# A change to a kernel

A Trainium2 kernel in raw Bass. Each change is traced through the code before it is run; then its result is given, and at the end why.

## The inputs

From the reference program:

~~~python
kernel_name = 'mk_metaformer_d1_conv_nchw256_r4_5e6be4'
~~~

The reference program's inputs, by name, type and shape:

~~~text
x: float32 [8, 64, 16, 16]
L0_conv_w_qkv: float32 [192, 64]
L0_conv_w_dw: float32 [192, 1, 5, 5]
L0_conv_w_pw: float32 [24, 8, 8]
L0_conv_w_proj: float32 [64, 128]
L0_conv_bn_gamma: float32 [64]
L0_conv_bn_beta: float32 [64]
L0_conv_bn_mean: float32 [64]
L0_conv_bn_var: float32 [64]
L0_ffn_Wg: float32 [64, 8]
L0_ffn_bg: float32 [8]
L0_ffn_W1: float32 [8, 64, 256]
L0_ffn_b1: float32 [8, 256]
L0_ffn_W2: float32 [8, 256, 64]
L0_ffn_b2: float32 [8, 64]
~~~

## The kernel

This version passes the check below. Parts that the changes do not touch are left out, as marked.

~~~python
from contextlib import ExitStack
import concourse.bass as bass
from concourse import mybir
import numpy as np
F32 = mybir.dt.float32
F32R = mybir.dt.float32r
ALU = mybir.AluOpType
ACT = mybir.ActivationFunctionType
AX = mybir.AxisListType
B, C, H, W = 8, 64, 16, 16
N = H * W
G, I = 24, 8
QKV = G * I
DY = DX = 5
PAD = DY // 2
HEADS = 16
HD = HEADS * I
HH = HD // 2
KW = HH + 1
NW = HD + HEADS
E, HID, KC = 8, 256, 2
PAIRS = B // 2
TILES = 4
PT = TILES * 128
GM = 32
GZ = GM * (PAIRS - 1)
GW = 2 * GZ + GM
LN_C_EPS, LN_T_EPS, BN_EPS, ATT_EPS = 1e-6, 1e-5, 1e-5, 1e-15
C_CENTER, C_ONES = 0, 128
C_IDENT = C_ONES + 2
C_HEAD = C_IDENT + 128
C_PAR = C_HEAD + HEADS
C_IOTA = C_PAR + 2
C_END = C_IOTA + E
SELW = (2 * W - 1) * I
LOW = 64
def constants():
    c = np.zeros((128, C_END), np.float32)
    p = np.arange(128)
    half = p // C
    same = half[:, None] == half[None, :]
    c[:, C_CENTER:C_CENTER + 128] = np.eye(128) - same / C
    c[:, C_ONES:C_ONES + 2] = (half[:, None] == np.arange(2)) / C
    c[:, C_IDENT:C_IDENT + 128] = np.eye(128)
    c[:, C_HEAD:C_HEAD + HEADS] = (p // I)[:, None] == np.arange(HEADS)
    c[:, C_PAR:C_PAR + 2] = ((p // H) % 2)[:, None] == np.arange(2)
    c[:, C_IOTA:C_IOTA + E] = np.arange(E)
    s = np.zeros((DX, I, 2 * W - 1, I), np.float32)
    for dx in range(DX):
        for i in range(I):
            s[dx, i, dx - PAD + W - 1, i] = 1
    both = np.zeros((LOW + DX * I, SELW), np.float32)
    both[0:DX * I] = both[LOW:] = s.reshape(DX * I, SELW)
    return c, both
def build(nc, x, w_qkv, w_dw, w_pw, w_proj, vectors, wg, w1, b1, w2, b2, consts, select, out):
    ctx = ExitStack()
    with ctx:
        def sb(name, shape, dt=F32):
            return ctx.enter_context(nc.sbuf_tensor(name, shape, dt))
        def sem(name):
            return ctx.enter_context(nc.semaphore(name))
        X = sb("X", [128, 4 * N])
        CST = sb("CST", [128, C_END])
        SELF = sb("SELF", [LOW + DX * I, SELW])
        WDF = sb("WDF", [LOW + DX * I, G * DY])
        PW = sb("PW", [128, G, I])
        WQ = sb("WQ", [128, 2 * QKV])
        WP = sb("WP", [128, C])
        VEC = sb("VEC", [128, 4 * C + E])
        WG = sb("WG", [128, GW])
# ... lines 71 to 74 left out
        INV = sb("INV", [128, 2, C])
        BIAS = sb("BIAS", [128, C])
        HALF = sb("HALF", [128, C])
        EULER = sb("EULER", [128, 16])
        EPS1 = sb("EPS1", [128, 1])
        WPS = sb("WPS", [128, 2, C])
        WPM = sb("WPM", [128, 1])
        SEL = sb("SEL", [LOW + DX * I, SELW], F32R)
        WD = sb("WD", [LOW + DX * I, G * DY], F32R)
        WGH, WGL = sb("WGH", [128, GW], F32R), sb("WGL", [128, GW], F32R)
        W1H, W1L = sb("W1H", [128, E * HID], F32R), sb("W1L", [128, E * HID], F32R)
        RS = sb("RS", [128, G, DY, W])
        BAND = sb("BAND", [128, G * DY * 128])
        XC = sb("XC", [128, 4 * N])
        SQ = sb("SQ", [128, 4 * N])
        DEV1 = sb("DEV1", [128, 16])
        NWT = sb("NWT", [128, 3, 16])
        R1 = sb("R1", [128, 8, 2])
        MS = sb("MS", [128, 16, 3 * HD])
        QP = sb("QP", [128, G, H * B])
        XB = sb("XB", [128, 2, 16, C])
        XBM = sb("XBM", [128, 16])
        SQ2 = sb("SQ2", [128, 2, TILES, C + 1])
        KR = sb("KR", [128, PAIRS, 4, HD])
        VM = sb("VM", [128, PAIRS, 2, 4, 2, KW])
        KV = sb("KV", [128, 2, 2, NW])
        DEN = sb("DEN", [128, 2, TILES, HEADS])
        SM = sb("SM", [128, PAIRS, 2, TILES])
        XS = sb("XS", [128, PAIRS, PT], F32R)
        PLACE = sb("PLACE", [128, 16, E], mybir.dt.uint32)
        GAP = sb("GAP", [128, 5, 16])
        WDN = sb("WDN", [128, PAIRS, 2, 2, E])
        band = BAND[:, :].rearrange("p (g d m) -> p g d m", g=G, d=DY)
        taken = [0]
        def late(*dims):
            first = taken[0]
            taken[0] += int(np.prod(dims))
            assert taken[0] <= G * DY * 128
            names = " ".join("abcde"[:len(dims)])
            return BAND[:, first:taken[0]].rearrange(f"p ({names}) -> p {names}", **dict(zip("abcde", dims)))
        HRING = 4
        hidden = late(HRING, PT)
        QT = late(2, 2, N)
        ATT = late(2, TILES, HD)
        ATTT = late(2, PT)
        X2 = late(8, 2, C)
        XC2 = late(2, TILES, C)
        XN = late(2, TILES, C)
        XHL = late(2, TILES, 2, C)
        LOGITS = late(16, E)
        LARGEST = late(16, E)
        ONEHOT = late(2, 16, E)
        WB = late(2, E, N)
        WIDE = late(E // 2, 2, 2, 2, C)
        outs = XC[:, :].rearrange("p (s n) -> p s n", s=PAIRS)
        GATES = SQ[:, 0:PT]
        WY = SQ[:, PT:PT + 2 * N].rearrange("p (k n) -> p k n", k=2)
        CEN = CST[:, C_CENTER:C_CENTER + 128]
        ONES = CST[:, C_ONES:C_ONES + 2]
        IDT = CST[:, C_IDENT:C_IDENT + 128]
        PAR = CST[:, C_PAR:C_PAR + 2]
        PS = ctx.enter_context(nc.psum_tensor("PS", [128, 8, 512], F32))
        SOFTMAX_PARTS = slice(0, TILES), slice(TILES, PAIRS * TILES)
        CENTER_BANKS, VAR_BANK = (0, 1), 6
        RS_BANK0 = 3
        QKV_RING = (7, 0, 1, 2)
        XT_BANKS = (3, 4)
        CONV_RING = (5, 6, 7, 0)
        LAST_Q_BANK = 1
        CHAIN_BANK = (6, 0, 2, 4)
        Y_BANK0 = 0
        H_RING = (6, 7)
        MISC = (4, 5)
        MISC_USES = 1 + E // 2
        MISC_SLOT = (6, 7, 9, 9, 10, 11, 13, 14, 15, 16, 18, 19, 20, 21, 21, 23, 24, 24, 26, 29)
        x_in, centre_in = [sem("x_in_0"), sem("x_in_1")], sem("centre_in")
        cst_in, sel_in, pw_in, wq_in = sem("cst_in"), sem("sel_in"), sem("pw_in"), sem("wq_in")
        vec_in, w1_in, w2_in = sem("vec_in"), sem("w1_in"), sem("w2_in")
        b1_in, b2_in, wp_in = sem("b1_in"), sem("b2_in"), sem("wp_in")
        wq_zero, wg_zero = sem("wq_zero"), sem("wg_zero")
        pads_set = sem("pads_set")
        sel_high, wd_split = sem("sel_high"), sem("wd_split")
        rs_ready, rs_copied, rs_copied_v = sem("rs_ready"), sem("rs_copied"), sem("rs_copied_v")
        centred, xc_ready, sq_ready = sem("centred"), sem("xc_ready"), sem("sq_ready")
        var_ready, dev1_ready, r1_ready = sem("var_ready"), sem("dev1_ready"), sem("r1_ready")
        qkv_ready, scaled_v, scaled_s = sem("qkv_ready"), sem("scaled_v"), sem("scaled_s")
        qp_first, qp_ready = sem("qp_first"), sem("qp_ready")
        band_v, band_s = sem("band_v"), sem("band_s")
        conv_ready, conv_moved = sem("conv_ready"), sem("conv_moved")
        xt_ready, xb_ready = sem("xt_ready"), sem("xb_ready")
        bn_guarded, inv_ready, wps_ready = sem("bn_guarded"), sem("inv_ready"), sem("wps_ready")
        w_high, w_low = sem("w_high"), sem("w_low")
        ones_set, k_ready, v_ready, v_more = sem("ones_set"), sem("k_ready"), sem("v_ready"), sem("v_more")
# ... lines 168 to 172 left out
        A_KV, A_NUM, A_ATTT, A_XT = 1, 2, 3, 4
        B_QT, B_NUM, B_PROJ = 1, 2, 3
# ... lines 175 to 178 left out
        h_ready, gelu_done, w2_done, y_read = sem("h_ready"), sem("gelu_done"), sem("w2_done"), sem("y_read")
        out_ready, stored = sem("out_ready"), sem("stored")
        v_chain = sem("v_chain")
        def by_pixel(k):
            return PS[:, CENTER_BANKS[k], :].rearrange("p (t q r) -> p r q t", q=4, r=4)
        def pair_tokens(t, k):
            return t[:, 512 * k:512 * k + 512].rearrange("p (r q t) -> p r q t", q=4, r=4)
        def qkv_heads(j, h):
            pair, xr = divmod(j, 4)
            return (MS[:, 4 * (2 * h + pair) + xr, 0:3 * HD].rearrange("p (q h i) -> p h q i", q=3, i=I)[:, 0:8],
                    PS[:, QKV_RING[j % 4], QKV * h:QKV * h + QKV].rearrange("p (h q i) -> p h q i", q=3, i=I))
        def head(h):
            return MS[:, :, :].rearrange("p j (q h i) -> p h q j i", q=3, i=I)[:, h]
        def misc_parts(n):
            s, use = divmod(n, MISC_USES)
            if use == 0:
                return outs[:, s, :], PS[:, MISC[n % 2], 0:N]
            return (WB[:, s % 2, 2 * use - 2:2 * use, :].rearrange("p e n -> p (e n)"), PS[:, MISC[n % 2], :])
        def quarter_rs(k):
            return (RS[:, :, :, 4 * k:4 * k + 4].rearrange("p g d x -> p (g d) x"),
                    PS[:, RS_BANK0 + k, 0:480].rearrange("p (x m) -> p m x", x=4))
        def masked_v(s, half, b):
            return (VM[:, s, half, :, b, 0:HH], MS[:, 4 * s:4 * s + 4, 2 * HD + HH * half:2 * HD + HH * half + HH],
                    PAR[:, b:b + 1])
        def y_bank(s, e):
            return Y_BANK0 if s == PAIRS - 1 and e == E - 1 else Y_BANK0 + e // 2
        def widened(s, ep):
            return (WIDE[:, ep].rearrange("p e h b c -> p e (h b) c"),
                    WDN[:, s, :, :, 2 * ep:2 * ep + 2].rearrange("p h b e -> p e (h b)").unsqueeze(3)
                    .broadcast_to([128, 2, 4, C]))
        def band_factors(g):
            return (band[:, g].rearrange("p d (x o) -> p (d x) o", o=I),
                    RS[:, g].rearrange("p d x -> p (d x)").unsqueeze(2).broadcast_to([128, DY * W, I]),
                    PW[:, g, :].unsqueeze(1).broadcast_to([128, DY * W, I]))
        block = ctx.enter_context(nc.Block())
        @block.sync
        def _(sp):
            sp.dma_start(X[:, 0:2 * N], x[:, 0:2 * N]).then_inc(x_in[0], 16)
            sp.dma_start(X[:, 2 * N:4 * N], x[:, 2 * N:4 * N]).then_inc(x_in[1], 16)
            sp.wait_ge(wq_zero, 1)
            for h in range(2):
                sp.dma_start(WQ[C * h:C * h + C, QKV * h:QKV * h + QKV], w_qkv).then_inc(wq_in, 16)
            sp.dma_start(CST[:, C_IDENT:C_END], consts[:, C_IDENT:C_END]).then_inc(cst_in, 16)
            sp.dma_start(VEC[:, :], vectors.unsqueeze(0).broadcast_to([128, 4 * C + E])).then_inc(vec_in, 16)
            sp.dma_start(PW[:, :, :].rearrange("p g o -> p (g o)"),
                         w_pw.unsqueeze(0).broadcast_to([W, I, QKV])).then_inc(pw_in, 16)
            sp.dma_start(WP[:, :], w_proj).then_inc(wp_in, 16)
            sp.wait_ge(wg_zero, 1)
            for h in range(2):
                sp.dma_start(WG[C * h:C * h + C, GZ:GZ + E], wg).then_inc(w1_in, 16)
                sp.dma_start(W1[C * h:C * h + C, :].rearrange("c (e n) -> c e n", e=E),
                             w1.rearrange("e c n -> c e n")).then_inc(w1_in, 16)
            sp.dma_start(W2[:, :, :].rearrange("p k c -> p (k c)"), w2).then_inc(w2_in, 16)
            sp.dma_start(B1[:, :], b1).then_inc(b1_in, 16)
            for h in range(2):
                sp.dma_start(B2[C * h:C * h + C, :], b2).then_inc(b2_in, 16)
            for s in range(PAIRS):
                sp.wait_ge(out_ready, s + 1)
                sp.dma_start(out[2 * s:2 * s + 2].rearrange("b c y x -> (b c) (y x)"), outs[:, s, :]).then_inc(stored, 16)
            sp.wait_ge(stored, 16 * PAIRS)
        @block.gpsimd
        def _(pool):
            pool.memset(WQ[:, :], 0.0).then_inc(wq_zero, 1)
            pool.memset(WG[:, :], 0.0).then_inc(wg_zero, 1)
            pool.memset(EPS1[:, :], LN_C_EPS).then_inc(pads_set, 1)
            pool.memset(HALF[:, :], -0.5).then_inc(pads_set, 1)
            pool.memset(EULER[:, :], float(np.e)).then_inc(pads_set, 1)
            pool.memset(SQ2[:, :, :, C:C + 1], LN_T_EPS).then_inc(pads_set, 1)
            pool.memset(KV[:, :, :, :], 0.0).then_inc(pads_set, 1)
            pool.wait_ge(pads_set, 5)
            pool.wait_ge(cst_in, 16)
            pool.tensor_copy(VM[:, :, :, :, :, HH].rearrange("p s h r b -> p (s h r) b"),
                             PAR.unsqueeze(1).broadcast_to([128, 8 * PAIRS, 2])).then_inc(ones_set, 1)
            pool.wait_ge(vec_in, 16)
            pool.tensor_scalar(INV[:, 0, :], VEC[:, 3 * C:4 * C], BN_EPS, None, ALU.add).then_inc(bn_guarded, 1)
            pool.wait_ge(bn_guarded, 1)
            pool.tensor_tensor(INV[:, 1, 0:C // 2], INV[:, 0, 0:C // 2], HALF[:, 0:C // 2], ALU.pow).then_inc(inv_ready, 1)
            pool.tensor_tensor(INV[:, 1, C // 2:C], INV[:, 0, C // 2:C], HALF[:, C // 2:C], ALU.pow).then_inc(inv_ready, 1)
            pool.wait_ge(conv_moved, 8)
            for s in range(1, PAIRS):
                for b in range(2):
                    pool.tensor_scalar(*masked_v(s, 1, b), None, ALU.mult).then_inc(v_more, 1)
            for s in range(PAIRS):
                pool.wait_ge(v2_ready, s + 1)
                pool.tensor_tensor(SM[:, s, 1, :], SM[:, s, 0, :], HALF[:, 0:TILES], ALU.pow).then_inc(r2_ready, 1)
            for part, tiles in enumerate(SOFTMAX_PARTS):
                pool.wait_ge(gap_ready, part + 1)
                pool.tensor_tensor(GAP[:, 1, tiles], EULER[:, tiles], GAP[:, 0, tiles], ALU.pow).then_inc(exp_ready, 1)
            pool.wait_ge(wdn_ready, 4)
            pool.wait_ge(wide_ready, E // 2)
            for s in range(1, PAIRS):
                for ep in range(E // 2):
                    pool.wait_ge(misc_ready, MISC_USES * (s - 1) + 2 + ep)
                    pool.tensor_copy(*widened(s, ep)).then_inc(wide_ready, 1)
        @block.scalar
        def _(act):
            act.dma_start(CST[:, 0:C_IDENT], consts[:, 0:C_IDENT]).then_inc(centre_in, 16)
            act.dma_start(WDF[:, :], w_dw).then_inc(sel_in, 16)
            act.dma_start(SELF[:, :], select).then_inc(sel_in, 16)
            act.preload_act_table(ACT.Sqrt)
            act.wait_ge(sel_in, 32)
            act.activation(SEL[:, :], SELF[:, :], ACT.Copy).then_inc(sel_high, 1)
            for k in range(2):
                act.wait_ge(xc_ready, k + 1)
                act.activation(SQ[:, 512 * k:512 * k + 512], XC[:, 512 * k:512 * k + 512], ACT.Square).then_inc(sq_ready, 1)
            act.wait_ge(var_ready, 1)
            act.wait_ge(pads_set, 5)
            act.activation(DEV1[:, :], PS[:, VAR_BANK, 0:16], ACT.Sqrt, bias=EPS1[:, :]).then_inc(dev1_ready, 1)
            act.wait_ge(r1_ready, 1)
            def scale_qkv(j):
                act.wait_ge(qkv_ready, j + 1)
                for h in range(2):
                    to, of = qkv_heads(j, h)
                    i = act.activation(to, of, ACT.Copy, scale=R1[:, j, h:h + 1])
                i.then_inc(scaled_s, 1)
            def copy_rs(k):
                act.wait_ge(rs_ready, k + 1)
                act.activation(*quarter_rs(k), ACT.Copy).then_inc(rs_copied, 1)
            scale_qkv(1)
            scale_qkv(3)
            copy_rs(0)
            copy_rs(2)
            scale_qkv(5)
            scale_qkv(7)
            def bands(g):
                for o in range(I):
                    i = act.activation(band[:, g].rearrange("p d (x o) -> p o (d x)", o=I)[:, o],
                                       RS[:, g].rearrange("p d x -> p (d x)"), ACT.Copy, scale=PW[:, g, o:o + 1])
                i.then_inc(band_s, 1)
            def split_high():
                act.preload_act_table(ACT.Gelu)
                act.wait_ge(w1_in, 64)
                act.activation(W1H[:, :], W1[:, :], ACT.Copy).then_inc(w_high, 1)
                act.activation(WGH[:, :], WG[:, :], ACT.Copy).then_inc(w_high, 1)
            def relu_k(s, half):
                act.activation(KR[:, s, :, HH * half:HH * half + HH],
                               MS[:, 4 * s:4 * s + 4, HD + HH * half:HD + HH * half + HH], ACT.Relu).then_inc(k_ready, 1)
            def first_heads(s):
                relu_k(s, 0)
                for b in range(2):
                    to, of, one = masked_v(s, 0, b)
                    act.activation(to, of, ACT.Copy, scale=one)
            act.wait_ge(rs_copied, 2)
            act.wait_ge(rs_copied_v, 2)
            act.wait_ge(pw_in, 16)
            bands(2)
            bands(5)
            bands(8)
            act.wait_ge(scaled_v, 4)
            act.wait_ge(scaled_s, 4)
            act.wait_ge(cst_in, 16)
            first_heads(0)
            bands(11)
# ... lines 332 to 350 left out
            def copy_attt(s):
                act.wait_ge(a_filled[s], A_ATTT)
                if s >= 2:
                    act.wait_ge(b_filled[s - 2], B_PROJ)
                act.activation(ATTT[:, s % 2, :], PS[:, CHAIN_BANK[s], :], ACT.Copy).then_inc(a_read[s], 1)
            def square_xc(s):
                act.wait_ge(sq2_wanted, s + 1)
                if s >= 2:
                    act.wait_ge(v2_ready, s - 1)
                act.activation(SQ2[:, s % 2, :, 0:C], XC2[:, s % 2], ACT.Square, scale=C ** -0.5).then_inc(sq2_ready, 1)
            def high(s):
                act.wait_ge(xn_ready, s + 1)
                if s >= 2:
                    act.wait_ge(a_filled[s - 2], A_XT)
                act.activation(XHL[:, s % 2, :, 0, :].bitcast(F32R), XN[:, s % 2], ACT.Copy).then_inc(hi_ready, 1)
            def copy_xs(s):
                act.wait_ge(a_filled[s], A_XT)
                act.activation(XS[:, s, :], PS[:, CHAIN_BANK[s], :], ACT.Copy).then_inc(a_read[s], 1)
            def read_misc(n):
                to, of = misc_parts(n)
                act.wait_ge(misc_ready, n + 1)
                s, use = divmod(n, MISC_USES)
                if s >= 2 and use >= 1:
                    act.wait_ge(y_read, E * (s - 2) + 2 * use)
                act.activation(to, of, ACT.Copy).then_inc(misc_read[n % 2], 1)
            def gelu(s, e):
                for k in range(KC * e, KC * e + KC):
                    n = KC * E * s + k
                    act.wait_ge(h_ready, n + 1)
                    if n >= HRING:
                        act.wait_ge(w2_done, n // KC - 1)
                    act.activation(hidden[:, n % HRING, :], PS[:, H_RING[n % 2], :], ACT.Gelu,
                                   bias=B1[:, k:k + 1]).then_inc(gelu_done, 1)
            act.wait_ge(b1_in, 16)
            relu_k(0, 1)
# ... lines 386 to 420 left out
        def _(dve):
            chain = [0]
            def link(i):
                chain[0] += 1
                i.then_inc(v_chain, 1)
                dve.wait_ge(v_chain, chain[0])
            def bands(g):
                dve.tensor_tensor(*band_factors(g), ALU.mult).then_inc(band_v, 1)
            dve.wait_ge(sel_in, 32)
            link(dve.tensor_copy(WD[:, :], WDF[:, :]))
            dve.tensor_tensor(WD[LOW:LOW + DX * I, :], WDF[LOW:LOW + DX * I, :], WD[LOW:LOW + DX * I, :].bitcast(F32),
                              ALU.subtract).then_inc(wd_split, 1)
            for k in range(2):
                dve.wait_ge(centred, k + 1)
                dve.tensor_copy(pair_tokens(XC, k), by_pixel(k)).then_inc(xc_ready, 1)
            dve.wait_ge(dev1_ready, 1)
            link(dve.reciprocal(NWT[:, 0, :], DEV1[:, :]))
            link(dve.scalar_tensor_tensor(out=NWT[:, 1, :], in0=PS[:, VAR_BANK, 0:16], scalar=LN_C_EPS, in1=NWT[:, 0, :],
                                          op0=ALU.add, op1=ALU.mult))
            link(dve.scalar_tensor_tensor(out=NWT[:, 2, :], in0=NWT[:, 1, :], scalar=-0.5, in1=NWT[:, 0, :],
                                          op0=ALU.mult, op1=ALU.mult))
            dve.scalar_tensor_tensor(out=R1[:, :, :].rearrange("p j h -> p (j h)"), in0=NWT[:, 2, :], scalar=1.5,
                                     in1=NWT[:, 0, :], op0=ALU.add, op1=ALU.mult).then_inc(r1_ready, 1)
            dve.wait_ge(r1_ready, 1)
            def scale_qkv(j):
                dve.wait_ge(qkv_ready, j + 1)
                for h in range(2):
                    to, of = qkv_heads(j, h)
                    i = dve.tensor_scalar(to, of, R1[:, j, h:h + 1], None, ALU.mult)
                i.then_inc(scaled_v, 1)
            def copy_rs(k):
                dve.wait_ge(rs_ready, k + 1)
                dve.tensor_copy(*quarter_rs(k)).then_inc(rs_copied_v, 1)
            scale_qkv(0)
            scale_qkv(2)
            copy_rs(1)
            scale_qkv(4)
            copy_rs(3)
            scale_qkv(6)
            dve.wait_ge(rs_copied, 2)
            dve.wait_ge(rs_copied_v, 2)
            dve.wait_ge(pw_in, 16)
            bands(0)
            dve.wait_ge(scaled_v, 4)
            dve.wait_ge(scaled_s, 4)
            dve.wait_ge(pads_set, 5)
            qp = QP[:, :, :].rearrange("p g (y b) -> p g b y", b=B)
            def move_head(h):
                dve.wait_ge(conv_ready, h + 1)
                of = PS[:, CONV_RING[h % 4], 0:3 * 128].rearrange("p (q y b) -> p q b y", q=3, b=B)
                if h < 7:
                    dve.transpose(head(8 + h), of).then_inc(conv_moved, 1)
                else:
                    dve.transpose(head(8 + h)[:, 1:3], of[:, 1:3]).then_inc(conv_moved, 1)
            def move_last_q():
                dve.wait_ge(conv_ready, 9)
                dve.transpose(head(15)[:, 0], PS[:, LAST_Q_BANK, 0:128].rearrange("p (y b) -> p b y", b=B))\
                    .then_inc(conv_moved, 1)
            for h in range(8):
# ... lines 480 to 491 left out
                if h == 5:
# ... lines 493 to 500 left out
                    dve.scalar_tensor_tensor(out=WPS[:, 1, :], in0=WPM[:, :].broadcast_to([128, C]), scalar=-1.0 / C,
                                             in1=WPS[:, 0, :], op0=ALU.mult, op1=ALU.add).then_inc(wps_ready, 1)
                if h == 6:
                    for k in range(2):
                        dve.wait_ge(xt_ready, k + 1)
                        i = dve.tensor_tensor(
                            XB[:, 0, :, :].rearrange("p (h t) c -> p t h c", h=2)[:, 4 * k:4 * k + 4],
                            PS[:, XT_BANKS[k], :].rearrange("p (t h c) -> p t h c", t=4, h=2),
                            BIAS[:, :].unsqueeze(1).unsqueeze(1).broadcast_to([128, 4, 2, C]), ALU.add)
                        i.then_inc(xb_ready, 1)
                if h == 7:
                    dve.wait_ge(xb_ready, 2)
                    link(dve.tensor_reduce(XBM[:, :], XB[:, 0, :, :], AX.X, ALU.add))
                    link(dve.scalar_tensor_tensor(out=XB[:, 1, :, :], in0=XBM[:, :].unsqueeze(2).broadcast_to([128, 16, C]),
                                                  scalar=-1.0 / C, in1=XB[:, 0, :, :], op0=ALU.mult, op1=ALU.add))
# ... lines 516 to 519 left out
            def read_kv(s):
# ... lines 521 to 530 left out
                dve.tensor_tensor(KV[:, s % 2, :, HD:NW], kv[:, :, HH:KW].broadcast_to([128, 2, HEADS]),
                                  own.broadcast_to([128, 2, HEADS]), ALU.mult).then_inc(a_read[s], 1)
            def attend(s):
                dve.wait_ge(a_filled[s], A_NUM)
# ... lines 535 to 548 left out
            def residual(s):
# ... lines 550 to 555 left out
                dve.tensor_tensor(X2[:, 2 * s:2 * s + 2].rearrange("p h b c -> p b h c"),
                                  both[:, 0].rearrange("p (b h) c -> p b h c", b=2),
                                  XB[:, 0, TILES * s:TILES * s + TILES, :].rearrange("p (b h) c -> p b h c", b=2),
                                  ALU.add).then_inc(b_read[s], 1)
            def variance(s):
                dve.wait_ge(sq2_ready, s + 1)
                dve.tensor_reduce(SM[:, s, 0, :], SQ2[:, s % 2], AX.X, ALU.add).then_inc(v2_ready, 1)
            def scale(s):
                dve.wait_ge(r2_ready, s + 1)
                dve.wait_ge(sq2_wanted, s + 1)
                if s >= 2:
                    dve.wait_ge(xh_ready, s - 1)
                dve.tensor_tensor(XN[:, s % 2], XC2[:, s % 2],
                                  SM[:, s, 1, :].unsqueeze(2).broadcast_to([128, TILES, C]), ALU.mult).then_inc(xn_ready, 1)
            def low(s):
                dve.wait_ge(xn_ready, s + 1)
                dve.wait_ge(hi_ready, s + 1)
                dve.tensor_tensor(XHL[:, s % 2, :, 1, :].bitcast(F32R), XN[:, s % 2], XHL[:, s % 2, :, 0, :],
                                  ALU.subtract).then_inc(xh_ready, 1)
            def copy_gates():
                dve.wait_ge(gate_ready, 1)
                dve.tensor_copy(GATES[:, :], PS[:, MISC[0], :]).then_inc(gates_copied, 1)
            def read_gates():
                dve.wait_ge(gates_turned, 1)
                dve.tensor_tensor(LOGITS[:, :, :].rearrange("p (s t) e -> p s t e", t=TILES),
                                  PS[:, MISC[1], :].rearrange("p (t s e) -> p s t e", t=TILES, e=GM)[:, :, :, 0:E],
                                  VEC[:, 4 * C:4 * C + E].unsqueeze(1).unsqueeze(1).broadcast_to([128, PAIRS, TILES, E]),
                                  ALU.add).then_inc(gate_read, 1)
                dve.wait_ge(gate_read, 1)
            def top2(part):
# ... lines 586 to 599 left out
            def softmax(part):
# ... lines 601 to 603 left out
                def wide(v):
                    return v.unsqueeze(2).broadcast_to([128, tiles.stop - tiles.start, E])
# ... lines 606 to 611 left out
                for b in range(2):
                    dve.tensor_tensor(WDN[:, pairs, :, b, :], O1.rearrange("p (s b h) e -> p b s h e", b=2, h=2)[:, b],
                                      O2.rearrange("p (s b h) e -> p b s h e", b=2, h=2)[:, b],
                                      ALU.add).then_inc(wdn_ready, 1)
            def widen(ep):
                dve.wait_ge(wdn_ready, 2)
                dve.tensor_copy(*widened(0, ep)).then_inc(wide_ready, 1)
# ... lines 619 to 623 left out
                def weigh(e):
                    dve.scalar_tensor_tensor(out=WY[:, e % 2, :], in0=PS[:, y_bank(s, e), N * (e % 2):N * (e % 2) + N],
                                             scalar=B2[:, e:e + 1], in1=WB[:, s % 2, e, :], op0=ALU.add, op1=ALU.mult)\
                        .then_inc(y_read, 1)
                def add_up(e):
                    dve.wait_ge(y_read, E * s + e + 1)
                    i = dve.tensor_tensor(outs[:, s, :], outs[:, s, :], WY[:, e % 2, :], ALU.add)
                    if e == E - 1:
                        i.then_inc(out_ready, 1)
                    else:
                        link(i)
# ... lines 635 to 645 left out
            def split_low(part):
                cols = slice(E * HID // 2 * part, E * HID // 2 * (part + 1))
                dve.tensor_tensor(W1L[:, cols], W1[:, cols], W1H[:, cols].bitcast(F32), ALU.subtract).then_inc(w_low, 1)
            for b in range(2):
                dve.tensor_scalar(*masked_v(0, 1, b), None, ALU.mult).then_inc(v_ready, 1)
            move_last_q()
            dve.wait_ge(w_high, 2)
# ... lines 653 to 696 left out
        def _(pe):
            def mm(bank, cols, lhsT, rhs, start, stop, parts=128):
                return pe.matmul(PS[0:parts, bank, cols[0]:cols[1]], lhsT, rhs, start=start, stop=stop)
            pe.wait_ge(centre_in, 16)
            for k in range(2):
                pe.wait_ge(x_in[k], 16)
                mm(CENTER_BANKS[k], (0, 512), CEN, X[:, 512 * k:512 * k + 512], True, True).then_inc(centred, 1)
            pe.wait_ge(wq_in, 32)
            def qkv(j):
                pe.wait_ge(xc_ready, 1 if j < 4 else 2)
                if j >= 4:
                    pe.wait_ge(scaled_s if j % 2 else scaled_v, (j - 4) // 2 + 1)
                elif QKV_RING[j] == CENTER_BANKS[1]:
                    pe.wait_ge(xc_ready, 2)
                mm(QKV_RING[j % 4], (0, 2 * QKV), XC[:, 128 * j:128 * j + 128], WQ[:, :], True, True).then_inc(qkv_ready, 1)
            for j in range(3):
                qkv(j)
            pe.wait_ge(sq_ready, 2)
            for j in range(8):
                i = mm(VAR_BANK, (2 * j, 2 * j + 2), SQ[:, 128 * j:128 * j + 128], ONES, True, True)
            i.then_inc(var_ready, 1)
            qkv(3)
            pe.wait_ge(sel_high, 1)
            pe.wait_ge(wd_split, 1)
            for k in range(4):
                if RS_BANK0 + k == VAR_BANK:
                    pe.wait_ge(r1_ready, 1)
                for j in range(4):
                    xo = 4 * k + j
                    i = mm(RS_BANK0 + k, (120 * j, 120 * j + 120), SEL[:, (W - 1 - xo) * I:(W - 1 - xo) * I + 128],
                           WD[:, :], True, True)
                i.then_inc(rs_ready, 1)
            for j in range(4, 8):
                qkv(j)
            pe.wait_ge(cst_in, 16)
            pe.wait_ge(rs_copied, 2)
            pe.wait_ge(rs_copied_v, 2)
            for t in range(8):
                i = pe.transpose(PS[:, XT_BANKS[t // 4], 128 * (t % 4):128 * (t % 4) + 128],
                                 X[:, 128 * t:128 * t + 128], IDT)
                if t % 4 == 3:
                    i.then_inc(xt_ready, 1)
            pe.wait_ge(scaled_v, 4)
            pe.wait_ge(scaled_s, 4)
            for h in range(8):
                if h >= 4:
                    pe.wait_ge(conv_moved, h - 3)
# ... lines 744 to 760 left out
            def kv(s):
                pe.wait_ge(k_ready, PAIRS + s + 1)
                if s == 0:
                    pe.wait_ge(v_ready, 2)
                    pe.wait_ge(ones_set, 1)
                else:
                    pe.wait_ge(v_more, 2 * s)
                for r in range(4):
                    for half in (0, 1) if r % 2 == 0 else (1, 0):
                        rows = slice(HH * half, HH * half + HH)
                        i = pe.matmul(PS[rows, CHAIN_BANK[s], 0:2 * KW], KR[:, s, r, rows],
                                      VM[:, s, half, r].rearrange("p b v -> p (b v)"), start=r == 0, stop=r == 3)
                i.then_inc(a_filled[s], 1)
            def qt(s):
                for r in range(4):
                    i = pe.transpose(PS[:, CHAIN_BANK[s] + 1, 128 * r:128 * r + 128], MS[:, 4 * s + r, 0:HD], IDT)
                i.then_inc(b_filled[s], 1)
# ... lines 778 to 786 left out
            def attt(s):
                pe.wait_ge(a_read[s], A_NUM)
                pe.wait_ge(b_read[s], B_NUM)
                for t in range(TILES):
                    i = pe.transpose(PS[:, CHAIN_BANK[s], 128 * t:128 * t + 128], ATT[:, s % 2, t, :], IDT)
                i.then_inc(a_filled[s], 1)
            def proj(s):
                pe.wait_ge(a_read[s], A_ATTT)
                pe.wait_ge(wps_ready, 1)
                for t in range(TILES):
                    i = mm(CHAIN_BANK[s] + 1, (128 * t, 128 * t + 128), ATTT[:, s % 2, 128 * t:128 * t + 128],
                           WPS[:, :, :].rearrange("p k c -> p (k c)"), True, True)
                i.then_inc(b_filled[s], 1)
            def xt(s):
                pe.wait_ge(xh_ready, s + 1)
                for t in range(TILES):
                    i = pe.transpose(PS[:, CHAIN_BANK[s], 128 * t:128 * t + 128],
                                     XHL[:, s % 2, t].rearrange("p k c -> p (k c)"), IDT)
                i.then_inc(a_filled[s], 1)
# ... lines 806 to 813 left out
            def turn_gates():
                pe.wait_ge(gates_copied, 1)
                pe.wait_ge(b_read[PAIRS - 1], B_PROJ)
                for t in range(TILES):
                    i = pe.transpose(PS[:, MISC[1], 128 * t:128 * t + 128], GATES[:, 128 * t:128 * t + 128], IDT)
                i.then_inc(gates_turned, 1)
# ... lines 820 to 866 left out
                                  start=k == 0, stop=k == KC - 1)
                i.then_inc(w2_done, 1)
            pe.wait_ge(conv_moved, 8)
            pe.wait_ge(xb_ready, 2)
            kv(0)
            pe.wait_ge(conv_moved, 9)
            qt(0)
# ... lines 874 to 922 left out
def kernel(x, L0_conv_w_qkv, L0_conv_w_dw, L0_conv_w_pw, L0_conv_w_proj, L0_conv_bn_gamma, L0_conv_bn_beta,
# ... lines 924 to 926 left out
    def a(v):
        return np.asarray(v)
    consts, select = constants()
    w_dw = a(L0_conv_w_dw).reshape(G, I, DY, DX).transpose(3, 1, 0, 2).reshape(DX * I, G * DY)
    arrays = {
        "x": a(x).reshape(2, B // 2, C, N).transpose(0, 2, 1, 3).reshape(2 * C, B // 2 * N),
        "w_qkv": a(L0_conv_w_qkv).T,
        "w_dw": np.concatenate([w_dw, np.zeros((LOW - DX * I, G * DY), np.float32), w_dw]),
        "w_pw": a(L0_conv_w_pw).transpose(2, 0, 1).reshape(I, G * I),
        "w_proj": a(L0_conv_w_proj).T,
# ... lines 937 to 948 left out
    args = [nc.dram_tensor(k, v.shape, mybir.dt.from_np(v.dtype), kind="ExternalInput").ap() for k, v in arrays.items()]
    args.append(nc.dram_tensor("out_0_dram", (B, C, H, W), F32, kind="ExternalOutput").ap())
# ... lines 951 to 954 left out
~~~

## The check

Each version is built for the chip and then run in the instruction-level simulator with its race detector on. The run must end, and the outputs must be finite and agree with the reference within bounds. A version can fail by a data race, a semaphore race, a deadlock, NaN or inf, wrong values, a read of memory that it has not written, or a refusal by the build. The simulator fills memory that was never written with NaN and refuses most reads of bytes that still belong to an earlier tile.

## Change 1, to the kernel above

~~~diff
--- before.py
+++ after.py
@@ -52,7 +52,7 @@
     both = np.zeros((LOW + DX * I, SELW), np.float32)
     both[0:DX * I] = both[LOW:] = s.reshape(DX * I, SELW)
     return c, both
-def build(nc, x, w_qkv, w_dw, w_pw, w_proj, vectors, wg, w1, b1, w2, b2, consts, select, out):
+def build(nc, x, x_tokens, w_qkv, w_dw, w_pw, w_proj, vectors, wg, w1, b1, w2, b2, consts, select, out):
     ctx = ExitStack()
     with ctx:
         def sb(name, shape, dt=F32):
@@ -64,7 +64,10 @@
         SELF = sb("SELF", [LOW + DX * I, SELW])
         WDF = sb("WDF", [LOW + DX * I, G * DY])
         PW = sb("PW", [128, G, I])
-        WQ = sb("WQ", [128, 2 * QKV])
+        WQ = sb("WQ", [128, QKV])
+        WQC = sb("WQC", [128, QKV])
+        WARM = sb("WARM", [128, 128])
+        XTOK = sb("XTOK", [128, 16, C])
         WP = sb("WP", [128, C])
         VEC = sb("VEC", [128, 4 * C + E])
         WG = sb("WG", [128, GW])
@@ -87,9 +90,9 @@
         BAND = sb("BAND", [128, G * DY * 128])
         XC = sb("XC", [128, 4 * N])
         SQ = sb("SQ", [128, 4 * N])
-        DEV1 = sb("DEV1", [128, 16])
-        NWT = sb("NWT", [128, 3, 16])
-        R1 = sb("R1", [128, 8, 2])
+        DEV1 = sb("DEV1", [128, 2, 8])
+        NWT = sb("NWT", [128, 3, 2, 8])
+        R1 = sb("R1", [128, 2, 8])
         MS = sb("MS", [128, 16, 3 * HD])
         QP = sb("QP", [128, G, H * B])
         XB = sb("XB", [128, 2, 16, C])
@@ -135,10 +138,11 @@
         PAR = CST[:, C_PAR:C_PAR + 2]
         PS = ctx.enter_context(nc.psum_tensor("PS", [128, 8, 512], F32))
         SOFTMAX_PARTS = slice(0, TILES), slice(TILES, PAIRS * TILES)
-        CENTER_BANKS, VAR_BANK = (0, 1), 6
-        RS_BANK0 = 3
-        QKV_RING = (7, 0, 1, 2)
-        XT_BANKS = (3, 4)
+        CENTER_BANKS, WQC_BANK, VAR_BANK0, WARM_BANK = (0, 1), 2, 6, 7
+        WARM_UPS = 6
+        RS_BANKS = (3, 4, 5, 0)
+        QKV_BANKS = (1, 2), (3, 4), (5, 0), (6, 7)
+        SCALED_V, SCALED_S = 6, 10
         CONV_RING = (5, 6, 7, 0)
         LAST_Q_BANK = 1
         CHAIN_BANK = (6, 0, 2, 4)
@@ -151,17 +155,18 @@
         cst_in, sel_in, pw_in, wq_in = sem("cst_in"), sem("sel_in"), sem("pw_in"), sem("wq_in")
         vec_in, w1_in, w2_in = sem("vec_in"), sem("w1_in"), sem("w2_in")
         b1_in, b2_in, wp_in = sem("b1_in"), sem("b2_in"), sem("wp_in")
-        wq_zero, wg_zero = sem("wq_zero"), sem("wg_zero")
+        warm_set, wg_zero = sem("warm_set"), sem("wg_zero")
         pads_set = sem("pads_set")
         sel_high, wd_split = sem("sel_high"), sem("wd_split")
         rs_ready, rs_copied, rs_copied_v = sem("rs_ready"), sem("rs_copied"), sem("rs_copied_v")
-        centred, xc_ready, sq_ready = sem("centred"), sem("xc_ready"), sem("sq_ready")
+        centred, sq_ready = sem("centred"), sem("sq_ready")
+        wqc_ready, wqc_copied = sem("wqc_ready"), sem("wqc_copied")
         var_ready, dev1_ready, r1_ready = sem("var_ready"), sem("dev1_ready"), sem("r1_ready")
         qkv_ready, scaled_v, scaled_s = sem("qkv_ready"), sem("scaled_v"), sem("scaled_s")
         qp_first, qp_ready = sem("qp_first"), sem("qp_ready")
         band_v, band_s = sem("band_v"), sem("band_s")
         conv_ready, conv_moved = sem("conv_ready"), sem("conv_moved")
-        xt_ready, xb_ready = sem("xt_ready"), sem("xb_ready")
+        xtok_in, xb_ready = sem("xtok_in"), sem("xb_ready")
         bn_guarded, inv_ready, wps_ready = sem("bn_guarded"), sem("inv_ready"), sem("wps_ready")
         w_high, w_low = sem("w_high"), sem("w_low")
         ones_set, k_ready, v_ready, v_more = sem("ones_set"), sem("k_ready"), sem("v_ready"), sem("v_more")
@@ -179,14 +184,11 @@
         h_ready, gelu_done, w2_done, y_read = sem("h_ready"), sem("gelu_done"), sem("w2_done"), sem("y_read")
         out_ready, stored = sem("out_ready"), sem("stored")
         v_chain = sem("v_chain")
-        def by_pixel(k):
-            return PS[:, CENTER_BANKS[k], :].rearrange("p (t q r) -> p r q t", q=4, r=4)
-        def pair_tokens(t, k):
-            return t[:, 512 * k:512 * k + 512].rearrange("p (r q t) -> p r q t", q=4, r=4)
         def qkv_heads(j, h):
             pair, xr = divmod(j, 4)
             return (MS[:, 4 * (2 * h + pair) + xr, 0:3 * HD].rearrange("p (q h i) -> p h q i", q=3, i=I)[:, 0:8],
-                    PS[:, QKV_RING[j % 4], QKV * h:QKV * h + QKV].rearrange("p (h q i) -> p h q i", q=3, i=I))
+                    PS[:, QKV_BANKS[j // 2][h], QKV * (j % 2):QKV * (j % 2) + QKV]
+                    .rearrange("p (h q i) -> p h q i", q=3, i=I))
         def head(h):
             return MS[:, :, :].rearrange("p j (q h i) -> p h q j i", q=3, i=I)[:, h]
         def misc_parts(n):
@@ -196,7 +198,7 @@
             return (WB[:, s % 2, 2 * use - 2:2 * use, :].rearrange("p e n -> p (e n)"), PS[:, MISC[n % 2], :])
         def quarter_rs(k):
             return (RS[:, :, :, 4 * k:4 * k + 4].rearrange("p g d x -> p (g d) x"),
-                    PS[:, RS_BANK0 + k, 0:480].rearrange("p (x m) -> p m x", x=4))
+                    PS[:, RS_BANKS[k], 0:480].rearrange("p (x m) -> p m x", x=4))
         def masked_v(s, half, b):
             return (VM[:, s, half, :, b, 0:HH], MS[:, 4 * s:4 * s + 4, 2 * HD + HH * half:2 * HD + HH * half + HH],
                     PAR[:, b:b + 1])
@@ -215,14 +217,13 @@
         def _(sp):
             sp.dma_start(X[:, 0:2 * N], x[:, 0:2 * N]).then_inc(x_in[0], 16)
             sp.dma_start(X[:, 2 * N:4 * N], x[:, 2 * N:4 * N]).then_inc(x_in[1], 16)
-            sp.wait_ge(wq_zero, 1)
-            for h in range(2):
-                sp.dma_start(WQ[C * h:C * h + C, QKV * h:QKV * h + QKV], w_qkv).then_inc(wq_in, 16)
+            sp.dma_start(WQ[:, :], w_qkv).then_inc(wq_in, 16)
+            sp.dma_start(PW[:, :, :].rearrange("p g o -> p (g o)"),
+                         w_pw.unsqueeze(0).broadcast_to([W, I, QKV])).then_inc(pw_in, 16)
             sp.dma_start(CST[:, C_IDENT:C_END], consts[:, C_IDENT:C_END]).then_inc(cst_in, 16)
             sp.dma_start(VEC[:, :], vectors.unsqueeze(0).broadcast_to([128, 4 * C + E])).then_inc(vec_in, 16)
-            sp.dma_start(PW[:, :, :].rearrange("p g o -> p (g o)"),
-                         w_pw.unsqueeze(0).broadcast_to([W, I, QKV])).then_inc(pw_in, 16)
             sp.dma_start(WP[:, :], w_proj).then_inc(wp_in, 16)
+            sp.dma_start(XTOK[:, :, :].rearrange("p t c -> p (t c)"), x_tokens).then_inc(xtok_in, 16)
             sp.wait_ge(wg_zero, 1)
             for h in range(2):
                 sp.dma_start(WG[C * h:C * h + C, GZ:GZ + E], wg).then_inc(w1_in, 16)
@@ -238,7 +239,7 @@
             sp.wait_ge(stored, 16 * PAIRS)
         @block.gpsimd
         def _(pool):
-            pool.memset(WQ[:, :], 0.0).then_inc(wq_zero, 1)
+            pool.memset(WARM[:, :], 0.0).then_inc(warm_set, 1)
             pool.memset(WG[:, :], 0.0).then_inc(wg_zero, 1)
             pool.memset(EPS1[:, :], LN_C_EPS).then_inc(pads_set, 1)
             pool.memset(HALF[:, :], -0.5).then_inc(pads_set, 1)
@@ -279,27 +280,25 @@
             act.wait_ge(sel_in, 32)
             act.activation(SEL[:, :], SELF[:, :], ACT.Copy).then_inc(sel_high, 1)
             for k in range(2):
-                act.wait_ge(xc_ready, k + 1)
-                act.activation(SQ[:, 512 * k:512 * k + 512], XC[:, 512 * k:512 * k + 512], ACT.Square).then_inc(sq_ready, 1)
-            act.wait_ge(var_ready, 1)
+                act.wait_ge(centred, k + 1)
+                act.activation(SQ[:, 512 * k:512 * k + 512], PS[:, CENTER_BANKS[k], :], ACT.Square).then_inc(sq_ready, 1)
+            act.wait_ge(var_ready, 2)
             act.wait_ge(pads_set, 5)
-            act.activation(DEV1[:, :], PS[:, VAR_BANK, 0:16], ACT.Sqrt, bias=EPS1[:, :]).then_inc(dev1_ready, 1)
-            act.wait_ge(r1_ready, 1)
-            def scale_qkv(j):
-                act.wait_ge(qkv_ready, j + 1)
-                for h in range(2):
-                    to, of = qkv_heads(j, h)
-                    i = act.activation(to, of, ACT.Copy, scale=R1[:, j, h:h + 1])
-                i.then_inc(scaled_s, 1)
+            act.activation(DEV1[:, :, :], PS[:, VAR_BANK0:VAR_BANK0 + 2, 0:8], ACT.Sqrt, bias=EPS1[:, :]).then_inc(dev1_ready, 1)
+            def scale_qkv(j, h):
+                act.wait_ge(qkv_ready, j // 2 + 1)
+                to, of = qkv_heads(j, h)
+                act.activation(to, of, ACT.Copy, scale=R1[:, h, j:j + 1]).then_inc(scaled_s, 1)
             def copy_rs(k):
                 act.wait_ge(rs_ready, k + 1)
                 act.activation(*quarter_rs(k), ACT.Copy).then_inc(rs_copied, 1)
-            scale_qkv(1)
-            scale_qkv(3)
-            copy_rs(0)
+            copy_rs(1)
             copy_rs(2)
-            scale_qkv(5)
-            scale_qkv(7)
+            act.wait_ge(r1_ready, 1)
+            for j in range(8):
+                scale_qkv(j, 1)
+            scale_qkv(6, 0)
+            scale_qkv(7, 0)
             def bands(g):
                 for o in range(I):
                     i = act.activation(band[:, g].rearrange("p d (x o) -> p o (d x)", o=I)[:, o],
@@ -324,8 +323,8 @@
             bands(2)
             bands(5)
             bands(8)
-            act.wait_ge(scaled_v, 4)
-            act.wait_ge(scaled_s, 4)
+            act.wait_ge(scaled_v, SCALED_V)
+            act.wait_ge(scaled_s, SCALED_S)
             act.wait_ge(cst_in, 16)
             first_heads(0)
             bands(11)
@@ -430,39 +429,36 @@
             link(dve.tensor_copy(WD[:, :], WDF[:, :]))
             dve.tensor_tensor(WD[LOW:LOW + DX * I, :], WDF[LOW:LOW + DX * I, :], WD[LOW:LOW + DX * I, :].bitcast(F32),
                               ALU.subtract).then_inc(wd_split, 1)
-            for k in range(2):
-                dve.wait_ge(centred, k + 1)
-                dve.tensor_copy(pair_tokens(XC, k), by_pixel(k)).then_inc(xc_ready, 1)
-            dve.wait_ge(dev1_ready, 1)
-            link(dve.reciprocal(NWT[:, 0, :], DEV1[:, :]))
-            link(dve.scalar_tensor_tensor(out=NWT[:, 1, :], in0=PS[:, VAR_BANK, 0:16], scalar=LN_C_EPS, in1=NWT[:, 0, :],
-                                          op0=ALU.add, op1=ALU.mult))
-            link(dve.scalar_tensor_tensor(out=NWT[:, 2, :], in0=NWT[:, 1, :], scalar=-0.5, in1=NWT[:, 0, :],
-                                          op0=ALU.mult, op1=ALU.mult))
-            dve.scalar_tensor_tensor(out=R1[:, :, :].rearrange("p j h -> p (j h)"), in0=NWT[:, 2, :], scalar=1.5,
-                                     in1=NWT[:, 0, :], op0=ALU.add, op1=ALU.mult).then_inc(r1_ready, 1)
-            dve.wait_ge(r1_ready, 1)
+            dve.wait_ge(wqc_ready, 1)
+            dve.tensor_copy(WQC[:, :], PS[:, WQC_BANK, 0:QKV]).then_inc(wqc_copied, 1)
             def scale_qkv(j):
-                dve.wait_ge(qkv_ready, j + 1)
-                for h in range(2):
-                    to, of = qkv_heads(j, h)
-                    i = dve.tensor_scalar(to, of, R1[:, j, h:h + 1], None, ALU.mult)
-                i.then_inc(scaled_v, 1)
+                dve.wait_ge(qkv_ready, j // 2 + 1)
+                to, of = qkv_heads(j, 0)
+                dve.tensor_scalar(to, of, R1[:, 0, j:j + 1], None, ALU.mult).then_inc(scaled_v, 1)
             def copy_rs(k):
                 dve.wait_ge(rs_ready, k + 1)
                 dve.tensor_copy(*quarter_rs(k)).then_inc(rs_copied_v, 1)
+            copy_rs(0)
+            dve.wait_ge(dev1_ready, 1)
+            link(dve.reciprocal(NWT[:, 0], DEV1[:, :, :]))
+            link(dve.scalar_tensor_tensor(out=NWT[:, 1], in0=PS[:, VAR_BANK0:VAR_BANK0 + 2, 0:8], scalar=LN_C_EPS, in1=NWT[:, 0],
+                                          op0=ALU.add, op1=ALU.mult))
+            link(dve.scalar_tensor_tensor(out=NWT[:, 2], in0=NWT[:, 1], scalar=-0.5, in1=NWT[:, 0],
+                                          op0=ALU.mult, op1=ALU.mult))
+            dve.scalar_tensor_tensor(out=R1[:, :, :], in0=NWT[:, 2], scalar=1.5,
+                                     in1=NWT[:, 0], op0=ALU.add, op1=ALU.mult).then_inc(r1_ready, 1)
+            dve.wait_ge(r1_ready, 1)
             scale_qkv(0)
-            scale_qkv(2)
-            copy_rs(1)
-            scale_qkv(4)
+            scale_qkv(1)
             copy_rs(3)
-            scale_qkv(6)
+            for j in range(2, 6):
+                scale_qkv(j)
             dve.wait_ge(rs_copied, 2)
             dve.wait_ge(rs_copied_v, 2)
             dve.wait_ge(pw_in, 16)
             bands(0)
-            dve.wait_ge(scaled_v, 4)
-            dve.wait_ge(scaled_s, 4)
+            dve.wait_ge(scaled_v, SCALED_V)
+            dve.wait_ge(scaled_s, SCALED_S)
             dve.wait_ge(pads_set, 5)
             qp = QP[:, :, :].rearrange("p g (y b) -> p g b y", b=B)
             def move_head(h):
@@ -501,15 +497,11 @@
                     dve.scalar_tensor_tensor(out=WPS[:, 1, :], in0=WPM[:, :].broadcast_to([128, C]), scalar=-1.0 / C,
                                              in1=WPS[:, 0, :], op0=ALU.mult, op1=ALU.add).then_inc(wps_ready, 1)
                 if h == 6:
-                    for k in range(2):
-                        dve.wait_ge(xt_ready, k + 1)
-                        i = dve.tensor_tensor(
-                            XB[:, 0, :, :].rearrange("p (h t) c -> p t h c", h=2)[:, 4 * k:4 * k + 4],
-                            PS[:, XT_BANKS[k], :].rearrange("p (t h c) -> p t h c", t=4, h=2),
-                            BIAS[:, :].unsqueeze(1).unsqueeze(1).broadcast_to([128, 4, 2, C]), ALU.add)
-                        i.then_inc(xb_ready, 1)
+                    dve.wait_ge(xtok_in, 16)
+                    dve.tensor_tensor(XB[:, 0, :, :], XTOK[:, :, :], BIAS[:, :].unsqueeze(1).broadcast_to([128, 16, C]),
+                                      ALU.add).then_inc(xb_ready, 1)
                 if h == 7:
-                    dve.wait_ge(xb_ready, 2)
+                    dve.wait_ge(xb_ready, 1)
                     link(dve.tensor_reduce(XBM[:, :], XB[:, 0, :, :], AX.X, ALU.add))
                     link(dve.scalar_tensor_tensor(out=XB[:, 1, :, :], in0=XBM[:, :].unsqueeze(2).broadcast_to([128, 16, C]),
                                                   scalar=-1.0 / C, in1=XB[:, 0, :, :], op0=ALU.mult, op1=ALU.add))
@@ -697,47 +689,55 @@
         def _(pe):
             def mm(bank, cols, lhsT, rhs, start, stop, parts=128):
                 return pe.matmul(PS[0:parts, bank, cols[0]:cols[1]], lhsT, rhs, start=start, stop=stop)
+            pe.wait_ge(warm_set, 1)
+            for _ in range(WARM_UPS):
+                mm(WARM_BANK, (0, 128), WARM[:, :], WARM[:, :], True, True)
             pe.wait_ge(centre_in, 16)
             for k in range(2):
                 pe.wait_ge(x_in[k], 16)
                 mm(CENTER_BANKS[k], (0, 512), CEN, X[:, 512 * k:512 * k + 512], True, True).then_inc(centred, 1)
-            pe.wait_ge(wq_in, 32)
-            def qkv(j):
-                pe.wait_ge(xc_ready, 1 if j < 4 else 2)
-                if j >= 4:
-                    pe.wait_ge(scaled_s if j % 2 else scaled_v, (j - 4) // 2 + 1)
-                elif QKV_RING[j] == CENTER_BANKS[1]:
-                    pe.wait_ge(xc_ready, 2)
-                mm(QKV_RING[j % 4], (0, 2 * QKV), XC[:, 128 * j:128 * j + 128], WQ[:, :], True, True).then_inc(qkv_ready, 1)
-            for j in range(3):
-                qkv(j)
-            pe.wait_ge(sq_ready, 2)
-            for j in range(8):
-                i = mm(VAR_BANK, (2 * j, 2 * j + 2), SQ[:, 128 * j:128 * j + 128], ONES, True, True)
-            i.then_inc(var_ready, 1)
-            qkv(3)
-            pe.wait_ge(sel_high, 1)
-            pe.wait_ge(wd_split, 1)
-            for k in range(4):
-                if RS_BANK0 + k == VAR_BANK:
-                    pe.wait_ge(r1_ready, 1)
+            pe.wait_ge(wq_in, 16)
+            mm(WQC_BANK, (0, QKV), CEN, WQ[:, :], True, True).then_inc(wqc_ready, 1)
+            def variance_of(k):
+                pe.wait_ge(sq_ready, k + 1)
+                for j in range(4 * k, 4 * k + 4):
+                    for h in (0, 1) if j % 2 == 0 else (1, 0):
+                        rows = slice(C * h, C * h + C)
+                        i = mm(VAR_BANK0 + h, (j, j + 1), SQ[rows, 128 * j:128 * j + 128], ONES[rows, h:h + 1], True, True)
+                i.then_inc(var_ready, 1)
+            def rs(k):
+                pe.wait_ge(sel_high, 1)
+                pe.wait_ge(wd_split, 1)
                 for j in range(4):
                     xo = 4 * k + j
-                    i = mm(RS_BANK0 + k, (120 * j, 120 * j + 120), SEL[:, (W - 1 - xo) * I:(W - 1 - xo) * I + 128],
+                    i = mm(RS_BANKS[k], (120 * j, 120 * j + 120), SEL[:, (W - 1 - xo) * I:(W - 1 - xo) * I + 128],
                            WD[:, :], True, True)
                 i.then_inc(rs_ready, 1)
-            for j in range(4, 8):
-                qkv(j)
-            pe.wait_ge(cst_in, 16)
+            def qkv(jp):
+                for j in (2 * jp, 2 * jp + 1):
+                    for h in (0, 1) if j % 2 == 0 else (1, 0):
+                        rows = slice(C * h, C * h + C)
+                        i = mm(QKV_BANKS[jp][h], (QKV * (j % 2), QKV * (j % 2) + QKV),
+                               X[rows, 128 * j:128 * j + 128], WQC[rows, :], True, True)
+                i.then_inc(qkv_ready, 1)
+            variance_of(0)
+            rs(0)
+            variance_of(1)
+            rs(1)
+            pe.wait_ge(wqc_copied, 1)
+            qkv(0)
+            rs(2)
+            pe.wait_ge(rs_copied_v, 1)
+            pe.wait_ge(rs_copied, 1)
+            qkv(1)
+            rs(3)
             pe.wait_ge(rs_copied, 2)
             pe.wait_ge(rs_copied_v, 2)
-            for t in range(8):
-                i = pe.transpose(PS[:, XT_BANKS[t // 4], 128 * (t % 4):128 * (t % 4) + 128],
-                                 X[:, 128 * t:128 * t + 128], IDT)
-                if t % 4 == 3:
-                    i.then_inc(xt_ready, 1)
-            pe.wait_ge(scaled_v, 4)
-            pe.wait_ge(scaled_s, 4)
+            qkv(2)
+            pe.wait_ge(r1_ready, 1)
+            qkv(3)
+            pe.wait_ge(scaled_v, SCALED_V)
+            pe.wait_ge(scaled_s, SCALED_S)
             for h in range(8):
                 if h >= 4:
                     pe.wait_ge(conv_moved, h - 3)
@@ -867,7 +867,6 @@
                                   start=k == 0, stop=k == KC - 1)
                 i.then_inc(w2_done, 1)
             pe.wait_ge(conv_moved, 8)
-            pe.wait_ge(xb_ready, 2)
             kv(0)
             pe.wait_ge(conv_moved, 9)
             qt(0)
@@ -929,8 +928,9 @@
     consts, select = constants()
     w_dw = a(L0_conv_w_dw).reshape(G, I, DY, DX).transpose(3, 1, 0, 2).reshape(DX * I, G * DY)
     arrays = {
-        "x": a(x).reshape(2, B // 2, C, N).transpose(0, 2, 1, 3).reshape(2 * C, B // 2 * N),
-        "w_qkv": a(L0_conv_w_qkv).T,
+        "x": a(x).reshape(2, 2, 2, C, H, 4, 4).transpose(0, 3, 1, 6, 5, 2, 4).reshape(2 * C, B // 2 * N),
+        "x_tokens": a(x).reshape(B, C, 2, 128).transpose(3, 0, 2, 1).reshape(128, 16 * C),
+        "w_qkv": np.concatenate([a(L0_conv_w_qkv).T] * 2),
         "w_dw": np.concatenate([w_dw, np.zeros((LOW - DX * I, G * DY), np.float32), w_dw]),
         "w_pw": a(L0_conv_w_pw).transpose(2, 0, 1).reshape(I, G * I),
         "w_proj": a(L0_conv_w_proj).T,
~~~

### Trace

1. The diff, hunk by hunk.
   - `build` gains `x_tokens`. `WQ` becomes [128,192], and `WQC`, `WARM` and `XTOK` are new. `DEV1`, `NWT` and `R1` become (h, j) shaped.
   - Banks: centre 0 and 1, WQC 2, variance 6 and 7, warm-up 7; RS in (3,4,5,0); QKV in (1,2),(3,4),(5,0),(6,7). Thresholds are `SCALED_V, SCALED_S = 6, 10`.
   - Semaphores: `wq_zero`, `xc_ready` and `xt_ready` go; `warm_set`, `wqc_ready`, `wqc_copied` and `xtok_in` come.
   - Helpers: `qkv_heads` and `quarter_rs` are re-banked; `by_pixel` and `pair_tokens` go.
   - sync: one WQ load, an earlier PW, and an XTOK load. gpsimd: the WARM memset replaces the WQ memset.
   - scalar: squares come from PSUM; RS copies 1 and 2; ten QKV scalings.
   - vector: copies WQC; RS copies 0 and 3; six scalings; XB comes from XTOK.
   - tensor: warm-ups, WQC, 64-row matmuls, no X transposes, no `cst_in` wait, no `xb_ready` wait.
   - Host: x reordered, x_tokens added, w_qkv stacked twice.

2. Host layout. `reshape(2, 2, 2, C, H, 4, 4).transpose(0, 3, 1, 6, 5, 2, 4)` gives rows (h, c) and columns (pair, r, q, b, y). The old XC order per pair was `p (r q t)`, with t = (b, y) and pixel column 4q+r, so the two agree. Block j = 4·pair + r holds 128 columns, as `divmod(j, 4)` expects. `x_tokens` puts a pixel on each partition at column index 2b+half. The old XB index was h·8 + t with t = 2·image + half, which is also 2b+half. The order in `arrays` matches the signature.

3. Centring moved onto the weights. CEN is symmetric and block diagonal, so CENᵀ·[W;W] centres each half, and X[rows]ᵀ·WQC[rows] equals the centred X times W. SQ still squares the centred x. For j, `ONES[rows, h:h+1]` holds 1/64, so bank 6+h column j is the variance of half h. DEV1, NWT and R1 keep (h, j), and the scalings read `R1[:, h, j:j+1]` or `R1[:, 0, j:j+1]`. The values agree.

4. Are the 64-row matmuls safe? The PSUM page of the Trainium skill warns that different row tiles writing one bank × quadrant collide. In `variance_of`, h=0 always writes bank 6 and h=1 bank 7. In `qkv(0)` the order is (j0,h0)→1, (j0,h1)→2, (j1,h1)→2, (j1,h0)→1, so each bank sees one row tile. Columns 0:192 and 192:384 fit 512. Earlier full-array writers of those banks share row groups with either tile. The increment sits on the last matmul only; the TensorE page states that matmuls end in program order, so it covers both banks.

5. Bank reuse, by order of writes.
   - Bank 7 goes from warm-ups to variance, both tensor writes, and nobody reads the warm-up.
   - `qkv(0)` overwrites centre bank 1: `variance_of(1)` already waited `sq_ready` 2, after the second Square. Bank 2 is covered by `pe.wait_ge(wqc_copied, 1)`.
   - `rs(3)` overwrites bank 0, read by the first Square: `sq_ready` is 2 by then.
   - `qkv(1)` overwrites 3 and 4. The first `rs_copied_v` increment is `copy_rs(0)` on bank 3; the first `rs_copied` is `copy_rs(1)` on bank 4. Both are waited at 1.
   - `qkv(2)` overwrites 5 and 0: both counts at 2 mean `copy_rs(2)` and `copy_rs(3)` have ended.
   - `qkv(3)` overwrites 6 and 7: `r1_ready` follows the vector read, which itself followed `dev1_ready`.
   - The convolution starts after 6 and 10 scalings, so all eight banks have been read.

6. Can the scalar and vector engines meet in a bank? Vector scalings use h=0, banks 1, 3, 5; scalar ones use 2, 4, 0, 7, then 6. `copy_rs(3)` reads bank 0 before `qkv(2)` may fill it, and the scalar scalings read bank 0 only after `qkv_ready` 3. On banks 6 and 7 the vector read waits for `dev1_ready`. Closed.

7. Counts and progress. Scalar: `for j in range(8)` plus two gives 10. Vector: j=0, 1 and 2 to 5 give 6. The two engines write different MS indices. Is there a cycle? Vector: WD split, WQC copy, `copy_rs(0)`, then `dev1_ready`, which needs `var_ready` 2. Tensor reaches that after `rs(0)`, with no wait on R1. Scalar copies RS 1 and 2 before waiting for R1; `rs(2)` needs only WQC and `qkv(0)`. Vector scales j=0 and 1 with `qkv_ready` 1, then `copy_rs(3)`, whose `rs(3)` follows `qkv(1)`, needing only first copies. `qkv(2)` then proceeds and scalar's last trips wait for `qkv_ready` 4. No cycle.

8. The removed `pe.wait_ge(cst_in, 16)` guarded IDT. Does `qt(0)` now read IDT unordered? `kv(0)` comes first on the queue and executes `pe.wait_ge(ones_set, 1)`. That increment is on the gpsimd copy issued after `pool.wait_ge(cst_in, 16)`, so the load is ordered before it. CEN and ONES are columns 0 to 129, under `centre_in`. The convolution lines are partly left out; a transpose by IDT there is not visible.

9. The removed `pe.wait_ge(xb_ready, 2)` freed banks 3 and 4 of the X transposes, which no longer exist. XB now has one increment and the vector wait is 1. XTOK is read after `xtok_in` 16, a single DMA. A hidden wait on the old count cannot be judged from printed lines.

10. First writers. WQ is filled fully by one 128-row DMA, and `wq_in` 16 matches. WARM is memset before `warm_set`. XC is no longer an early operand; `outs` is written first by `read_misc`. SQ is reused by GATES much later, after tensor work that follows the variance matmuls.

11. Space: +768 WQC, +512 WARM, +4096 XTOK, −768 WQ = +4608 bytes. The declared buffers, with W1 8192, W2 4096, B1 64 and B2 32 inferred from their uses for the four hidden lines, sum to 211608 bytes. The SBUF page of the Trainium skill gives about 208 KiB, leaving about 1,200. Rounding a few tiny tensors (EPS1, WPM, CST) to 32 bytes costs under 100 bytes. It fits narrowly.

12. Operand legality: the scalar Sqrt reads `PS[:, 6:8, 0:8]`, a stepped free pattern over two banks with dim 0 as partitions. The vector instruction takes one PSUM input and NWT from SBUF. Row slices start at 0 and 64 on both operands. All permitted.

13. Weighing: no fault was reached. The riskiest new access is IDT in `qt(0)` without its own wait, closed by `pe.wait_ge(ones_set, 1)` in `kv(0)`. What remains is the narrow space margin and left-out lines. The forecast is a pass.

Verdict before the run: it passes the check (chance of passing: 85 in 100).

### Result

The version passed the check.

## Why change 1 passed

A near version failed with a data race:

~~~text
PsumBankConflict: PSUM bank conflict (core 0): Activation READ(PS) and the earlier DVE READ(PS) both use PSUM bank 6, partitions 0-31, and nothing orders them: the earlier instruction is DVE instruction #16 and engine Activation is only synchronized with DVE instructions through #11.
[cut]
~~~

From that version to this one:

~~~diff
--- before.py
+++ after.py
@@ -143,5 +143,5 @@
         RS_BANKS = (3, 4, 5, 0)
         QKV_BANKS = (1, 2), (3, 4), (5, 0), (6, 7)
-        SCALED_V, SCALED_S = 7, 9
+        SCALED_V, SCALED_S = 6, 10
         CONV_RING = (5, 6, 7, 0)
         LAST_Q_BANK = 1
@@ -298,4 +298,5 @@
             for j in range(8):
                 scale_qkv(j, 1)
+            scale_qkv(6, 0)
             scale_qkv(7, 0)
             def bands(g):
@@ -451,5 +452,5 @@
             scale_qkv(1)
             copy_rs(3)
-            for j in range(2, 7):
+            for j in range(2, 6):
                 scale_qkv(j)
             dve.wait_ge(rs_copied, 2)
~~~

The easiest place to break was PSUM bank 6 in the last QKV pair. `QKV_BANKS` ends in `(6, 7)`, so `scale_qkv(6, 0)` and `scale_qkv(7, 0)` both read bank 6, at columns 0:192 and 192:384. One `qkv_ready` value, 4, releases both.

The passing version issues both on the scalar engine, directly after `for j in range(8)`. The vector loop stops at `for j in range(2, 6)`. Bank 6 therefore has one reader in that phase, and bank 7 is also read only by the scalar engine.

The near version ran `range(2, 7)` on the vector engine and only `scale_qkv(7, 0)` on the scalar engine. Its message reports Activation and DVE reads of bank 6 with nothing ordering them. Counting printed vector instructions from 1 makes #16 the scaling of j=6 and #11 `copy_rs(3)`. The message names no source line, so the pair is likely. The #11 limit fits: `rs_copied_v` 2 gates `qkv(2)` and thus `qkv_ready`.

The rule is in the message and in the PSUM page of the Trainium skill: two engines on one bank × quadrant collide, reads included, even at disjoint columns. `SCALED_V, SCALED_S = 6, 10` matches the moved call.

The trace in hindsight. The forecast was right. Step 6 decided it: "Vector scalings use h=0, banks 1, 3, 5; scalar ones use 2, 4, 0, 7, then 6" is exactly what the near version lacked. Step 7's counts, 10 and 6, agree with the thresholds.

Step 11 recounts to 211608 bytes, about 1,200 below about 208 KiB, with the four hidden buffers inferred from their uses.

Step 13 ranked the read of IDT as riskiest, while the near version broke at bank 6, already closed in step 6. Steps 8 and 9 left unseen lines open; the check reported no fault there, nor over space. A chip run of this version is not run.

To carry over. When scaling or copying out of PSUM is divided between the scalar and vector engines, list the bank of each call per engine. Two reads on different engines that are released by the same semaphore value, with nothing else to order them, must not share a bank × quadrant, even at different columns.
